# A change to a kernel

A Trainium2 kernel in raw Bass. Each change is traced through the code before it is run; then its result is given, and at the end why.

## The inputs

From the reference program:

~~~python
kernel_name = 'mk_conv_preact_d4_conv_nhwc128_46fb7a'
~~~

The reference program's inputs, by name, type and shape:

~~~text
x: float32 [16, 64, 64, 128]
L0_conv_w_qkv: float32 [128, 384]
L0_conv_w_out: float32 [128, 128]
L0_conv_b_out: float32 [128]
L0_conv_g_ln: float32 [128]
L0_conv_b_ln: float32 [128]
L1_conv_w1: float32 [128, 128, 16, 2]
L1_conv_w2: float32 [128, 128, 16, 2]
L1_conv_ff_w0: float32 [128, 512]
L1_conv_ff_b0: float32 [512]
L1_conv_ff_w1: float32 [512, 128]
L1_conv_ff_b1: float32 [128]
L1_conv_ln_g: float32 [128]
L1_conv_ln_b: float32 [128]
L2_conv_in_proj_w: float32 [512, 128]
L2_conv_conv_w: float32 [256, 1, 3, 3]
L2_conv_conv_b: float32 [256]
L2_conv_x_proj_w: float32 [4, 40, 256]
L2_conv_dt_proj_w: float32 [4, 256, 8]
L2_conv_dt_proj_b: float32 [4, 256]
L2_conv_A_logs: float32 [1024, 16]
L2_conv_Ds: float32 [1024]
L2_conv_norm_g: float32 [256]
L2_conv_norm_b: float32 [256]
L2_conv_out_proj_w: float32 [128, 256]
L3_conv_w1: float32 [4, 32, 32]
L3_conv_dw: float32 [3, 3, 1, 128]
L3_conv_in_proj_w: float32 [256, 128]
L3_conv_conv1d_w: float32 [128, 3]
L3_conv_conv1d_b: float32 [128]
L3_conv_x_proj_w: float32 [24, 128]
L3_conv_dt_proj_w: float32 [128, 8]
L3_conv_dt_proj_b: float32 [128]
L3_conv_A_log: float32 [128, 8]
L3_conv_D_param: float32 [128]
L3_conv_out_proj_w: float32 [128, 128]
L3_conv_gamma: float32 [128]
L3_conv_beta: float32 [128]
L3_conv_w2: float32 [4, 32, 32]
L3_conv_wout: float32 [4, 32, 32]
~~~

## The kernel

This version passes the check below. Parts that the changes do not touch are left out, as marked.

~~~python
import numpy as np
import concourse.bass as bass
from concourse import mybir
from contextlib import ExitStack
LAYERS = 4
P = 128
HW = 64
L = HW * HW
NT = 512
NCH = L // NT
ROWS = NT // HW
PW = HW + 2
MODES = 16
HEADS, DH = 4, 32
KDIR = 4
SN = 16
SN3 = 8
RANK = 8
GROUPS = 32
def shape_constants():
# ... lines 21 to 39 left out
    m1 = np.zeros((P, 1)); m1[32:96] = -1
    m2 = np.zeros((P, 1)); m2[64:96] = -1
    return np.concatenate([eye, cen, ones, grp, head, fw.reshape(P, 64), fh.reshape(P, 64),
                           fi.reshape(P, 256), onehot, m1, m2], 1).astype(f)
CONST_COLS = {}
# ... lines 45 to 50 left out
def program(nc, x_in, consts, d, out):
# ... lines 52 to 56 left out
    with ctx:
        def sb(name, cols, dt=fp32):
# ... lines 59 to 69 left out
        BIG1 = sb("BIG1", 2 * L + 8)
        BIG2 = sb("BIG2", 2 * L)
        WORK = sb("WORK", 15360)
        CST = sb("CST", NCONST)
# ... lines 74 to 76 left out
        XP2 = sb("XP2", KDIR * 2 * 104); DTW2 = sb("DTW2", KDIR * 2 * P)
        DTB2 = sb("DTB2", KDIR * 2); AN2 = sb("AN2", KDIR * 2 * SN)
        TAP3 = sb("TAP3", 9 * P); TAPU3 = sb("TAPU3", 3 * P)
        WZ3 = sb("WZ3", P); XP3 = sb("XP3", 104); DTW3 = sb("DTW3", P); DTB3 = sb("DTB3", 1)
        AN3 = sb("AN3", SN3); WO3 = sb("WO3", P); W23 = sb("W23", P); WOUT3 = sb("WOUT3", P)
        SEL = sb("SEL", 32 * P, bf16)
        VEC = sb("VEC", 40)
        SM = sb("SM", 32)
        GST = sb("GST", NCH * 6)
        HST2 = sb("HST2", 2 * SN); HST3 = sb("HST3", SN3)
# ... lines 87 to 89 left out
        vec = {n: VEC[:, i:i + 1] for i, n in enumerate(names)}
        vcol = {n: i for i, n in enumerate(names)}
        cst = {n: CST[:, a:b] for n, (a, b) in CONST_COLS.items()}
        EYE = cst["eye"]
        PS = ctx.enter_context(nc.psum_tensor("PS", [P, 8, NT], fp32))
        def bank(i):
            return PS[:, i, :]
        XNF = XN[:, 0:L]
# ... lines 98 to 103 left out
        def ch(j, w=NT):
            return slice(j * w, (j + 1) * w)
        KC = BIG1[:, 0:L]
        KT = BIG1[:, L:2 * L]
        VT = WORK[:, 0:L]
        QT = WORK[:, L:2 * L]
        QC = WORK[:, 2 * L:3 * L]
# ... lines 111 to 113 left out
        T0 = 3 * L
        SQ = [WORK[:, T0 + NT * i:T0 + NT * (i + 1)] for i in range(2)]
        RS = [WORK[:, T0 + NT * i:T0 + NT * (i + 1)] for i in (2, 3)]
        LV = WORK[:, T0 + 4 * NT:T0 + 5 * NT]
        SPEC = BIG2[:, :].rearrange("p (x y r o) -> p x y r o", x=2, y=MODES, r=2)
        HF = BIG1[:, 0:L]
        XT = [WORK[:, NT * i:NT * (i + 1)] for i in range(2)]
        S1 = [a.rearrange("p (y b m) -> p y b m", y=MODES, b=3)
              for a in (BIG1[:, L:L + 3 * 1024], WORK[:, 1024:4096])]
        FS = [WORK[:, L + 2048 * i:L + 2048 * (i + 1)] for i in range(2)]
        FT = [WORK[:, 2 * L + 2048 * i:2 * L + 2048 * (i + 1)] for i in range(2)]
# ... lines 125 to 133 stand in the diff
                    at_col[0] += n
                    return WORK[:, at_col[0] - n:at_col[0]]
                s.A = [XN[:, w * i:w * (i + 1)] for i in range(4)]
                order = [n % 5 for n in range(15)] + [5] if states == 16 else list(range(states))
# ... lines 138 to 151 stand in the diff
                s.dt_raw = sample_sem(tag + "_dt_raw")
                s.softplus = sample_sem(tag + "_softplus")
                s.dt_steps = sample_sem(tag + "_dt_steps")
                s.dt_made = sample_sem(tag + "_dt_made")
                s.du_ready = sample_sem(tag + "_du_ready")
                s.b_bcast = sample_sem(tag + "_b_bcast")
                s.b_copied = sample_sem(tag + "_b_copied")
                s.c_bcast = sample_sem(tag + "_c_bcast")
                s.decay = sample_sem(tag + "_decay")
                s.drive = sample_sem(tag + "_drive")
                s.scanned = sample_sem(tag + "_scanned")
                s.carried = sample_sem(tag + "_carried")
# ... lines 164 to 169 stand in the diff
                    return v.rearrange("p (d l) -> p d l", l=L)[:, :, bass.ds(pos * NT, NT)]
                return v.rearrange("p (d h w) -> p d w h", h=HW, w=HW)[:, :, bass.ds(pos * ROWS, ROWS), :]
            def like(s, ap, k):
                if k % 2 == 0:
                    return ap.rearrange("p (d l) -> p d l", l=NT)
                return ap.rearrange("p (d w h) -> p d w h", w=ROWS, h=HW)
            def position(s, k, c):
                return c if k < 2 else c * -1 + (NCH - 1)
            def chunks(s, e, body):
# ... lines 179 to 191 stand in the diff
                return
            e.wait_ge(s, v)
        BD1, WU3 = BIG1[:, 2 * P:3 * P], BIG1[:, 3 * P:4 * P]
        Z2 = BIG1[:, :2 * L].rearrange("p (d l) -> p d l", l=L)
        Y2 = BIG2[:, :].rearrange("p (d l) -> p d l", l=L)
        Q2 = [WORK[:, 1024 * i:1024 * (i + 1)].rearrange("p (d l) -> p d l", l=NT) for i in range(2)]
        R2 = [WORK[:, 2048 + NT * i:2048 + NT * (i + 1)] for i in range(2)]
        LV2 = WORK[:, 3072:3584]
# ... lines 200 to 205 stand in the diff
        act_setup = sem("act_setup"); pe_setup = sem("pe_setup"); vec_ready = sem("vec_ready")
        sample_done = sem("sample_done"); next_sample = sem("next_sample")
        x_loaded = sample_sem("x_loaded"); spec_loaded = sample_sem("spec_loaded"); x_stored = sample_sem("x_stored")
# ... lines 209 to 230 left out
        c3_done = sample_sem("c3_done"); c3_act = sample_sem("c3_act"); u3_proj = sample_sem("u3_proj")
        u3_act = sample_sem("u3_act"); g3_gated = sample_sem("g3_gated"); g3_fused = sample_sem("g3_fused")
        g3_out = sample_sem("g3_out"); pad3 = sample_sem("pad3"); z3_proj = sample_sem("z3_proj"); z3_act = sample_sem("z3_act")
        block = ctx.enter_context(nc.Block())
        w3 = lambda ap, **k: ap.rearrange("p (a b) -> p a b", **k)
        XP2v = XP2[:, :].rearrange("p (k d c) -> p k d c", k=KDIR, d=2)
        LOADS = [(CST[:, :], consts), (VEC[:, 0:len(names)], d["vecs"]), (WK[:, :], d["wk"]), (WQV[:, :], d["wqv"]),
                 (WO0[:, :], d["wo0"]), (FW0[:, :], d["ffw0"]), (w3(FW1[:, :], a=4), d["ffw1"]),
                 (BIG1[:, 0:2 * P], d["inpx"]), (WZ2[:, :], d["inpz"]),
                 (TAP2[:, :], d["cw2"].partition_broadcast(P)), (WO2[:, :], d["wo2"]),
                 (DTW2[96:96 + RANK, :], d["dtw2"]), (DTB2[:, :], d["dtb2"]), (AN2[:, :], d["al2"]),
                 (TAP3[:, :], d["dw3"].partition_broadcast(P)), (WU3, d["inpu3"]), (WZ3[:, :], d["inpz3"]),
                 (TAPU3[:, :], d["cw3"].partition_broadcast(P)), (DTW3[96:96 + RANK, :], d["dtw3"]),
                 (DTB3[:, :], d["dtb3"]), (AN3[:, :], d["al3"]), (WO3[:, :], d["wo3"]), (XP3[:, 96:104], d["xdt3"])]
# ... lines 245 to 248 left out
        BLOCKS += [(XP3[:, 32 * r:32 * r + 2 * SN3], d["xbc3"]) for r in range(3)]
        NLOADS = 16 * (len(LOADS) + len(BLOCKS))
        @block.sync
        def _(e):
# ... lines 253 to 258 left out
            with e.Fori(0, B) as b:
                e.dma_start(X[:, :], x_in[bass.ds(b, 1), :, :].rearrange("o p l -> (o p) l")).then_inc(x_loaded, 16)
                e.dma_start(BIG2[:, 0:L], d["spec1"]).then_inc(spec_loaded, 16)
                e.dma_start(BIG2[:, L:2 * L], d["spec2"]).then_inc(spec_loaded, 16)
# ... lines 263 to 272 left out
        @block.gpsimd
        def _(e):
# ... lines 275 to 293 stand in the diff
                            after(e, S.du_ready, 1, k, c, 1)
# ... lines 295 to 310 stand in the diff
                nc.gpsimd.memset(XN3[:, PW - 1, :], 0.0).then_inc(frame_zero, 1)
                edge = XN[:, PW - 1:PW - 1 + (PW - 1) * PW].rearrange("p (h w) -> p h w", w=PW)[:, :, 0:2]
                e.wait_ge(frame_zero, done + 2)
                nc.gpsimd.memset(edge, 0.0).then_inc(frame_zero, 1)
            with e.Fori(0, B) as b:
                if LAYERS > 2:
                    e.wait_ge(gn_stats, 3)
                    frame(0)
                    scan(S2)
                    e.wait_ge(S2.y_taken, KDIR * NCH)
# ... lines 321 to 324 left out
                        nc.gpsimd.tensor_tensor(Y2[:, :, ch(j)], Y2[:, :, ch(j)], Z2[:, :, ch(j)], MUL).then_inc(y_gated, 1)
                if LAYERS > 3:
# ... lines 327 to 332 stand in the diff
                        e.wait_ge(z3_act, NCH)
                        nc.gpsimd.tensor_tensor(Y3[:, ch(j)], Y3[:, ch(j)], Z3[:, ch(j)], MUL).then_inc(g3_gated, 1)
# ... lines 335 to 337 left out
        def _(e):
            def mm(o, w, r, start=True, stop=True):
                return nc.tensor.matmul(o, w, r, start=start, stop=stop)
            def group_norm(layer):
                e.wait_ge(gn_stats, layer + 1)
                mm(bank(7)[:, 0:1], cst["grp"], SM[:, 0:1]).then_inc(gn_mean, 1)
                e.wait_ge(gn_var, layer + 1)
                mm(bank(7)[:, 1:2], cst["grp"], SM[:, 4:5]).then_inc(gn_gvar, 1)
                e.wait_ge(xn_ready, 2 * layer + 2)
            def tail(layer, project):
                base = NCH * min(layer, 2)
                def variance(j):
# ... lines 350 to 352 left out
                    mm(bank(2 + j % 2), cst["ones"], SQ[j % 2]).then_inc(t_var, 1)
# ... lines 354 to 360 left out
            def block0():
                for j in range(NCH):
                    if j >= 2:
                        e.wait_ge(k_copied, j - 1)
                    mm(bank(j % 2), WK[:, :], XNF[:, ch(j)]).then_inc(k_proj, 1)
# ... lines 366 to 396 left out
                mm(bank(6)[:, P:2 * P], CT, WO0[:, :]).then_inc(m2_made, 1)
# ... lines 398 to 400 left out
            def block1():
# ... lines 402 to 427 left out
                for x in range(2):
                    for q in range(4):
# ... lines 430 to 434 left out
                        for i in range(4):
                            y = 4 * q + i
                            o = bank(4 + q % 2)[:, ch(i, P)]
                            mm(o, SPEC[:, x, y, 0, :], S1[x][:, y, 1:3, :].rearrange("p b m -> p (b m)"), True, False)
                            r = mm(o, SPEC[:, x, y, 1, :], S1[x][:, y, 0:2, :].rearrange("p b m -> p (b m)"), False, True)
# ... lines 440 to 449 left out
                for x in range(2):
                    for j in range(NCH):
# ... lines 452 to 455 left out
                        for i in range(2):
                            r = mm(bank(2 + j % 2)[:, 256 * i:256 * (i + 1)], FT[x][:, ch(2 * j + i, P)], cst["fi"])
                        r.then_inc(f_inv, 1)
                e.wait_ge(f_sum, 2 * NCH)
                def hidden(j):
                    for f in range(4):
                        if j:
                            e.wait_ge((h_reluA, h_reluV)[f // 2], 2 * (j - 1) + f % 2 + 1)
                        mm(bank(4 + f), FW0[:, ch(f, P)], HF[:, ch(j)]).then_inc(h_proj, 1)
                def project(j):
# ... lines 466 to 470 left out
                    e.wait_ge(h_reluV, 2 * j + 2)
                    for f in range(4):
# ... lines 473 to 484 stand in the diff
                        .then_inc(S.rows_ready, 1)
                def steps(k, c, h):
                    after(e, S.split_cast, 4, k, c, 2)
                    if h == 0:
                        after(e, S.softplus, 6 * w, k, c, 0)
                    else:
# ... lines 491 to 504 stand in the diff
                            if n + ahead < N:
                                f(k, c, par, n + ahead)
                            elif nxt:
                                f(*nxt, 1 - par, n + ahead - N)
                        after(e, S.weighed, N, k, c, n + 1)
                        if n == 0:
                            after(e, S.y_taken, 1, k, c, 0)
# ... lines 512 to 525 stand in the diff
                bcast_c(0, 0, 0, 1)
                bcast_b(0, 0, 0, 2)
                bcast_b(0, 0, 0, 3)
                bcast_b(0, 0, 0, 4)
                S.chunks(e, body)
            def block2():
                e.wait_ge(frame_zero, 3)
                for j in range(NCH):
                    for h in range(2):
# ... lines 535 to 537 left out
                        for t in range(9):
                            r = mm(bank(c % 4), TAP2[:, 256 * t + P * h:256 * t + P * (h + 1)], xn_tap(j, t), t == 0, t == 8)
                        r.then_inc(conv_done, 1)
                e.wait_ge(conv_act, 2 * NCH)
                scan(S2)
                e.wait_ge(S2.y_taken, KDIR * NCH)
                for j in range(NCH):
                    for h in range(2):
# ... lines 546 to 549 left out
                        mm(bank(4 + h), WZ2[:, ch(h, P)], xn_mid(j)).then_inc(z_proj, 1)
                def mean(j):
                    if j >= 2:
                        e.wait_ge(y_cent, j - 1)
                    mm(bank(j % 2), cst["ones"], Y2[:, 0, ch(j)], True, False)
                    mm(bank(j % 2), cst["ones"], Y2[:, 1, ch(j)], False, True).then_inc(y_mean, 1)
                def variance(j):
# ... lines 557 to 559 left out
                    mm(bank(2 + j % 2), cst["ones"], Q2[j % 2][:, 0, :], True, False)
                    mm(bank(2 + j % 2), cst["ones"], Q2[j % 2][:, 1, :], False, True).then_inc(y_var, 1)
                def project(j):
# ... lines 563 to 565 left out
                    mm(bank(6 + j % 2), WO2[:, 0:P], Y2[:, 0, ch(j)], True, False)
                    mm(bank(6 + j % 2), WO2[:, P:2 * P], Y2[:, 1, ch(j)], False, True).then_inc(y_out, 1)
# ... lines 568 to 571 left out
                    variance(j)
                    if j:
                        project(j - 1)
# ... lines 575 to 602 stand in the diff
                    e.wait_ge(g3_gated, j + 1)
                    return mm(bank(j % 2), WO3[:, :], Y3[:, ch(j)])
                e.wait_ge(S3.y_taken, NCH)
                tail(2, project)
                for j in range(NCH):
# ... lines 608 to 610 left out
                    mm(bank(4 + j % 2), WOUT3[:, :], Y3[:, ch(j)]).then_inc(g3_out, 1)
            e.wait_ge(weights_in, NLOADS)
            e.wait_ge(vec_setup, 1)
            mm(bank(7)[:, 0:1], cst["cen"], vec["b_out"])
            mm(bank(7)[:, 1:2], cst["cen"], vec["ffb1"]).then_inc(pe_setup, 1)
            e.wait_ge(vec_ready, 1)
            with e.Fori(0, B) as b:
                for layer, run in enumerate((block0, block1, block2, block3)[:LAYERS]):
# ... lines 619 to 622 left out
        def _(e):
            chain = [0]
            chain_sem = [act_setup]
            def act(o, i, f, **k):
                return nc.scalar.activation(o, i, f, **k)
# ... lines 628 to 631 left out
            def group_norm(layer):
                e.wait_ge(gn_gvar, layer + 1)
                link(act(SM[:, 6:7], bank(7)[:, 1:2], ACT.Ln, bias=vec["eps"]))
                act(SM[:, 7:8], SM[:, 6:7], ACT.Exp, scale=-0.5).then_inc(gn_rstd, 1)
            def tail(layer, bias):
                base = NCH * layer
                def rstd(j):
# ... lines 639 to 644 left out
                    act(RS[j % 2], LV, ACT.Exp, scale=-0.5).then_inc(t_rstd, 1)
                for j in range(NCH):
# ... lines 647 to 649 left out
                    act(SQ[j % 2], bank(j % 2), ACT.Square, bias=bias).then_inc(t_sq, 1)
# ... lines 651 to 653 left out
            def block0():
                for j in range(NCH):
                    e.wait_ge(k_proj, j + 1)
                    act(KC[:, ch(j)], bank(j % 2), ACT.Copy).then_inc(k_copied, 1)
                for g in range(2 * NCH):
                    e.wait_ge(q_shifted, g + 1)
                    act(w3(VT[:, ch(g, 256)], a=2), w3(bank(2 + g % 4), a=2)[:, :, P:2 * P], ACT.Copy).then_inc(v_copied, 1)
                e.wait_ge(k_shift, 1)
                e.wait_ge(k_copied, NCH)
                act(KC, KC, ACT.Exp, bias=KMX[:, 9:10], accum_out=KMX[:, 10:11]).then_inc(k_exp, 1)
                for i in range(4):
                    e.wait_ge(q_shifted, 4 * i + 4)
                    act(QT[:, ch(i, 1024)], QT[:, ch(i, 1024)], ACT.Exp).then_inc(q_exp, 1)
                for g in range(NCH):
                    e.wait_ge(qT_made, g + 1)
                    act(QC[:, ch(g)], bank(2 + g % 2), ACT.Copy).then_inc(qT_copied, 1)
                tail(0, vec["b_out_c"])
            def block1():
                def spectra(x, q):
# ... lines 673 to 680 left out
                    act(o, ps, ACT.Copy, scale=-1.0).then_inc(f_specn, 1)
# ... lines 682 to 684 left out
                for x in range(2):
                    for q in range(4):
# ... lines 687 to 689 left out
                        act(o, w3(bank(4 + q % 2), a=8), ACT.Copy).then_inc(f_mixc, 1)
                for x in range(2):
                    for q in range(4):
                        e.wait_ge(f_mixT, 4 * x + q + 1)
                        act(FT[x][:, ch(q)], bank(q % 2), ACT.Copy).then_inc(f_mixTc, 1)
                def relu(j):
                    for f in range(2):
# ... lines 697 to 699 left out
                        act(H1[j % 2][:, ch(f)], bank(4 + f), ACT.Relu, bias=vec[f"ffb0_{f}"]).then_inc(h_reluA, 1)
                base = NCH
                def square(j):
# ... lines 703 to 705 left out
                    act(SQ[j % 2], bank(j % 2), ACT.Square, bias=vec["ffb1_c"]).then_inc(t_sq, 1)
                def rstd(j):
# ... lines 708 to 710 left out
                    link(act(LV, bank(2 + j % 2), ACT.Ln, bias=vec["eps"]))
                    if j >= 2:
                        e.wait_ge(x_added, base + j - 1)
                    act(RS[j % 2], LV, ACT.Exp, scale=-0.5).then_inc(t_rstd, 1)
                relu(0)
                for j in range(NCH):
                    if j + 1 < NCH:
                        relu(j + 1)
                    square(j)
# ... lines 720 to 737 stand in the diff
                    if part == 0:
                        after(e, S.dt_raw, w, k, c, h + 1)
                        after(e, S.dt_steps, 2 * w, k, c, 2 * h)
                        act(S.TA, bank(7 - h), ACT.Abs, bias=bias).then_inc(S.softplus, 1)
                        own(1)
                        act(S.E, S.TA, ACT.Exp, scale=-1.0).then_inc(S.softplus, 1)
                    elif part == 1:
                        own(2)
                        act(S.TA, S.E, ACT.Square, bias=vec["series"], scale=3 ** -0.5).then_inc(S.softplus, 1)
                        act(S.MK, S.E, ACT.Relu, bias=vec["edge"], scale=-1.0).then_inc(S.softplus, 1)
# ... lines 748 to 756 stand in the diff
                    act(S.Bs[n % 4], bank(4 + n % 2), ACT.Copy).then_inc(S.b_copied, 1)
                def body(k, c, par, prv, nxt):
                    for n in range(N):
                        if n + 2 < N:
# ... lines 761 to 788 stand in the diff
            def exp_and_log():
                e.preload_act_table_set("natural_log_exp_and_others")
            def block2():
                for j in range(NCH):
                    for h in range(2):
                        c = 2 * j + h
                        e.wait_ge(conv_done, c + 1)
                        act(BIG1[:, h * L + j * NT:h * L + (j + 1) * NT], bank(c % 4), ACT.Silu,
                            bias=vec[f"cb{h}"]).then_inc(conv_act, 1)
                exp_and_log()
                e.wait_ge(conv_act, 2 * NCH)
                scan(S2)
                e.wait_ge(S2.du_ready, KDIR * NCH)
                for j in range(NCH):
                    for h in range(2):
                        e.wait_ge(z_proj, 2 * j + h + 1)
                        act(Z2[:, h, ch(j)], bank(4 + h), ACT.Silu).then_inc(z_act, 1)
                exp_and_log()
# ... lines 807 to 811 left out
                def rstd(j):
# ... lines 813 to 815 left out
                    link(act(LV2, bank(2 + j % 2), ACT.Ln, bias=vec["eps"], scale=0.5))
                    if j >= 2:
                        e.wait_ge(y_norm, j - 1)
                    act(R2[j % 2], LV2, ACT.Exp, scale=-0.5).then_inc(y_rstd, 1)
                square(0)
                for j in range(NCH):
                    if j + 1 < NCH:
# ... lines 823 to 841 stand in the diff
                    e.wait_ge(t_var, base + j + 1)
                    if base + j:
                        e.wait_ge(t_rstd, base + j)
                    link(act(LV, bank(2 + j % 2), ACT.Ln, bias=vec["eps"]))
                    if j >= 2:
                        e.wait_ge(g3_fused, j - 1)
                    act(RS[j % 2], LV, ACT.Exp, scale=-0.5).then_inc(t_rstd, 1)
# ... lines 849 to 856 left out
            exp_and_log()
            e.wait_ge(weights_in, NLOADS)
            for t in (AN2, AN3):
                link(act(t[:, :], t[:, :], ACT.Exp))
                link(act(t[:, :], t[:, :], ACT.Copy, scale=-1.0))
            with e.Fori(0, B) as b:
                chain[0], chain_sem[0] = 0, act_chain
                for layer, run in enumerate((block0, block1, block2, block3)[:LAYERS]):
# ... lines 865 to 869 left out
        def _(e):
# ... lines 871 to 901 left out
            def tail(layer, bias, g, b):
                for j in range(NCH):
                    e.wait_ge(t_rstd, NCH * layer + j + 1)
                    t = RS[j % 2]
                    V.scalar_tensor_tensor(t, bank(j % 2), bias, t, ADD, MUL).then_inc(t_norm, 1)
# ... lines 907 to 909 left out
            def block0():
# ... lines 911 to 934 left out
                V.tensor_tensor(CT, bank(6)[:, 0:P], cst["head"], MUL).then_inc(ctx_masked, 1)
# ... lines 936 to 940 left out
            def block1():
# ... lines 942 to 974 left out
                def relu(j):
                    for f in range(2, 4):
# ... lines 977 to 979 left out
                        V.tensor_scalar(H1[j % 2][:, ch(f)], bank(4 + f), vec[f"ffb0_{f}"], 0.0, ADD, MAX).then_inc(h_reluV, 1)
                relu(0)
                for j in range(NCH):
# ... lines 983 to 985 left out
                    t = RS[j % 2]
                    V.scalar_tensor_tensor(t, bank(j % 2), vec["ffb1_c"], t, ADD, MUL).then_inc(t_norm, 1)
# ... lines 988 to 999 stand in the diff
                    V.scalar_tensor_tensor(S.TA, S.TA, 13.0 / 16, S.E, ADD, MUL).then_inc(S.dt_steps, 1)
# ... lines 1001 to 1006 stand in the diff
                    y = S.cols(BIG2, S.y0, k, pos)
                    if k == 0:
                        u = S.cols(BIG1, S.u0, k, pos)
                        for h in range(w):
                            dd = vec[f"Dt{h}" if w == 2 else "Dp3"]
# ... lines 1012 to 1020 left out
                def states(k, c, n):
                    after(e, S.decay, N, k, c, n + 1)
                    after(e, S.drive, N, k, c, n + 1)
                    after(e, S.carried, N, k, c, n + 1 - N)
                    q = S.Bq[n]
                    for h in range(w):
                        a, b = S.A[n % 4][:, ch(h)], q[:, ch(h)]
# ... lines 1028 to 1030 left out
                        r = V.tensor_tensor_scan(b, a, b, 0.0 if first else S.HST[:, w * n + h:w * n + h + 1], MUL, ADD)
                    r.then_inc(S.scanned, 1)
                def body(k, c, par, prv, nxt):
                    rev = k >= 2
                    for n in range(N):
                        q = S.Bq[n]
                        after(e, S.scanned, N, k, c, n + 1)
                        last = 0 if rev else NT - 1
                        ends = q.rearrange("p (d l) -> p d l", l=NT)[:, :, last]
                        if isinstance(c, int) and c == NCH - 1:
                            V.memset(S.HST[:, w * n:w * n + w], 0.0).then_inc(S.carried, 1)
                        else:
                            V.tensor_copy(S.HST[:, w * n:w * n + w], ends).then_inc(S.carried, 1)
                        if n + 1 < N:
                            states(k, c, n + 1)
                        elif nxt:
                            states(*nxt, 0)
                        after(e, S.c_bcast, N, k, c, n + 1)
                        after(e, S.carried, N, k, c, n + 1)
                        qv = q.rearrange("p (d l) -> p d l", l=NT)
                        V.tensor_tensor(qv, qv, bank(2 + n % 2).unsqueeze(1).to_broadcast([P, w, NT]), MUL)\
# ... lines 1052 to 1067 stand in the diff
            def block2():
                scan(S2)
                normalise(2, xn_again)
                e.wait_ge(S2.y_taken, KDIR * NCH)
# ... lines 1072 to 1081 left out
                for j in range(NCH):
# ... lines 1083 to 1087 left out
                    link(V.tensor_tensor(y, y, R2[j % 2].unsqueeze(1).to_broadcast([P, 2, NT]), MUL))
                    for h in range(2):
                        r = V.tensor_scalar(Y2[:, h, ch(j)], Y2[:, h, ch(j)], vec[f"ng{h}"], vec[f"nb{h}"], MUL, ADD)
                    r.then_inc(y_norm, 1)
                    if j:
# ... lines 1093 to 1098 stand in the diff
                    t = RS[j % 2]
                    V.tensor_tensor(t, bank(j % 2), t, MUL).then_inc(t_norm, 1)
                    e.wait_ge(t_norm, 2 * NCH + j + 1)
                    link(V.tensor_scalar(t, t, vec["gam3"], vec["bet3"], MUL, ADD))
                    e.wait_ge(z3_act, 2 * NCH)
# ... lines 1104 to 1114 left out
            V.tensor_copy(w3(SEL[:, :], a=32), cst["onehot"].unsqueeze(2).to_broadcast([P, 32, P]))
            for h in range(2):
                link(V.tensor_tensor(vec[f"Dt{h}"], vec[f"D{h}"], vec[f"D{h + 2}"], ADD))
                link(V.tensor_tensor(vec[f"Dt{h}"], vec[f"Dt{h}"], vec[f"D{h + 4}"], ADD))
                link(V.tensor_tensor(vec[f"Dt{h}"], vec[f"Dt{h}"], vec[f"D{h + 6}"], ADD))
            for t, wt, n in ((TAP2, BIG1[:, 0:256], 9), (TAP3, BD1, 9), (TAPU3, WU3, 3)):
# ... lines 1121 to 1123 left out
            link(V.tensor_copy(vec["b_out_c"], bank(7)[:, 0:1]))
            V.tensor_copy(vec["ffb1_c"], bank(7)[:, 1:2]).then_inc(vec_ready, 1)
            e.wait_ge(vec_ready, 1)
            with e.Fori(0, B) as b:
                chain[0], chain_sem[0] = 0, dve_chain
                for layer, run in enumerate((block0, block1, block2, block3)[:LAYERS]):
# ... lines 1130 to 1133 left out
def kernel(**inputs):
# ... lines 1135 to 1139 left out
    col = lambda v: v.reshape(P, 1)
# ... lines 1141 to 1143 left out
    cols = [a["L0_conv_b_out"], fill(0), a["L0_conv_g_ln"], a["L0_conv_b_ln"], a["L1_conv_ff_b1"], fill(0),
# ... lines 1145 to 1148 left out
    xp = a["L2_conv_x_proj_w"].reshape(KDIR, RANK + 2 * SN, 2, P).transpose(3, 0, 2, 1)
    xp3 = a["L3_conv_x_proj_w"].T
    ip2, ip3 = a["L2_conv_in_proj_w"].T, a["L3_conv_in_proj_w"].T
    halves = lambda w: w.reshape(*w.shape[:-1], 2, P)
# ... lines 1153 to 1183 left out
~~~

## The check

Each version is built for the chip and then run in the instruction-level simulator with its race detector on. The run must end, and the outputs must be finite and agree with the reference within bounds. A version can fail by a data race, a semaphore race, a deadlock, NaN or inf, wrong values, a read of memory that it has not written, or a refusal by the build. The simulator fills memory that was never written with NaN and refuses most reads of bytes that still belong to an earlier tile.

## Change 1, to the kernel above

~~~diff
--- before.py
+++ after.py
@@ -125,9 +125,10 @@
         H1 = [WORK[:, 2048 * i:2048 * (i + 1)] for i in range(2)]
         TB = [sb(f"TB{i}", NT, bf16) for i in range(2)]
         class Scan:
-            def __init__(s, tag, halves, states, dirs, at, u0, y0, xp, dtw, dtb, an, hst, d0):
-                s.tag, s.halves, s.states, s.dirs = tag, halves, states, dirs
-                (s.p_xp, s.p_c1, s.p_r1, s.p_c2, s.p_r2, s.p_c3, s.p_dt, s.p_sp, s.p_cb, s.p_sum, s.p_du) = at
+            def __init__(s, tag, halves, states, dirs, at, u0, y0, xp, dtw, dtb, an, hst):
+                s.halves, s.states, s.dirs, s.ahead = halves, states, dirs, not at
+                if at:
+                    (s.p_xp, s.p_c1, s.p_r1, s.p_c2, s.p_r2, s.p_c3, s.p_dt, s.p_sp, s.p_cb, s.p_sum, s.p_du) = at
                 w = halves * NT
                 at_col = [0]
                 def take(n):
@@ -138,14 +139,15 @@
                 bufs = [take(w) for _ in range(max(order) + 1)]
                 s.Bq = [bufs[i] for i in order]
                 s.back = [next(m for m in range(1, states + 1) if order[n - m] == order[n]) for n in range(states)]
-                s.DT = [take(w) for _ in range(2)]
-                s.DU = [take(w) for _ in range(2)]
+                s.DT = take(L) if s.ahead else [take(w) for _ in range(2)]
+                s.DU = BIG2[:, y0:y0 + L] if s.ahead else [take(w) for _ in range(2)]
+                s.TB = take(L // 2).bitcast(bf16) if s.ahead else [t[:, :] for t in TB]
                 s.Bs = [take(NT) for _ in range(4)]
                 s.R = take(NT)
                 s.LE = take(w)
                 s.TA, s.E, s.MK = (take(NT) for _ in range(3))
                 s.u0, s.y0 = u0, y0
-                s.XP, s.DTW, s.DTB, s.AN, s.HST, s.D = xp, dtw, dtb, an, hst, d0
+                s.XP, s.DTW, s.DTB, s.AN, s.HST = xp, dtw, dtb, an, hst
                 s.rows_ready = sample_sem(tag + "_rows_ready")
                 s.split_cast = sample_sem(tag + "_split_cast")
                 s.split_rest = sample_sem(tag + "_split_rest")
@@ -164,6 +166,8 @@
                 s.weighed = sample_sem(tag + "_weighed")
                 s.summed = sample_sem(tag + "_summed")
                 s.y_taken = sample_sem(tag + "_y_taken")
+            def of(s, buf, c, par):
+                return buf[:, c * NT:(c + 1) * NT] if s.ahead else buf[par]
             def cols(s, big, start, k, pos):
                 v = big[:, start:start + s.halves * L]
                 if k % 2 == 0:
@@ -179,13 +183,17 @@
                 def pair(k, c, before, after):
                     body(k, c, 0, before, (k, c + 1))
                     body(k, c + 1, 1, (k, c), after)
+                if s.ahead:
+                    for c in range(0, NCH, 2):
+                        pair(0, c, (0, c - 1) if c else None, (0, c + 2) if c + 2 < NCH else None)
+                    return
                 for k in range(s.dirs):
                     pair(k, 0, (k - 1, NCH - 1) if k else None, (k, 2))
                     with e.Fori(1, NCH // 2 - 1) as i:
                         pair(k, 2 * i, (k, 2 * i - 1), (k, 2 * i + 2))
                     pair(k, NCH - 2, (k, NCH - 3), (k + 1, 0) if k + 1 < s.dirs else None)
-        S2 = Scan("s2", 2, SN, KDIR, (0, 5, 3, 7, 5, 9, 3, (7, 11), (8, 11), (11, 14), 15), 0, 0, XP2, DTW2, DTB2, AN2, HST2, None)
-        S3 = Scan("s3", 1, SN3, 1, (0, 3, 2, 4, 3, 5, 2, (4,), (5,), (7,), 7), L + 4, 0, XP3, DTW3, DTB3, AN3, HST3, None)
+        S2 = Scan("s2", 2, SN, KDIR, (0, 5, 3, 7, 5, 9, 3, (7, 11), (8, 11), (11, 14), 15), 0, 0, XP2, DTW2, DTB2, AN2, HST2)
+        S3 = Scan("s3", 1, SN3, 1, None, L + 4, 0, XP3, DTW3, DTB3, AN3, HST3)
         def after(e, s, per_chunk, k, c, off):
             v = c * per_chunk + (k * NCH * per_chunk + off)
             if isinstance(v, int) and v <= 0:
@@ -200,6 +208,7 @@
         X1 = BIG1[:, 0:L + 2]
         X2G = BIG1[:, 0:L]
         U3 = BIG1[:, L + 4:2 * L + 4]
+        GROUPS3 = [(0, 1, 2), (3, 4), (5, 6), (7,)]
         Y3 = BIG2[:, 0:L]
         Z3 = BIG2[:, L:2 * L]
         weights_in = sem("weights_in"); zeroed = sem("zeroed"); vec_setup = sem("vec_setup")
@@ -275,19 +284,24 @@
             for t in (BD1, W23, WOUT3):
                 nc.gpsimd.memset(t[:, :], 0.0).then_inc(zeroed, 1)
             nc.gpsimd.memset(XP3[:, 0:96], 0.0).then_inc(zeroed, 1)
-            def scan(S):
+            def steps_of(S):
                 w, N = S.halves, S.states
                 def sum_dt(k, c, par, h):
                     after(e, S.dt_steps, 2 * w, k, c, 2 * h + 2)
                     after(e, S.softplus, 6 * w, k, c, 6 * h + 6)
-                    dt = S.DT[par][:, ch(h)]
+                    dt = S.of(S.DT, c, par)[:, ch(h)]
                     nc.gpsimd.tensor_tensor(dt, dt, S.LE[:, ch(h)], ADD).then_inc(S.dt_made, 1)
                 def make_du(k, c, par):
                     after(e, S.dt_made, w, k, c, w)
-                    after(e, S.drive, N, k, c, -N)
+                    if not S.ahead:
+                        after(e, S.drive, N, k, c, -N)
                     pos = S.position(k, c)
-                    nc.gpsimd.tensor_tensor(S.like(S.DU[par], k), S.like(S.DT[par], k), S.cols(BIG1, S.u0, k, pos),
+                    nc.gpsimd.tensor_tensor(S.like(S.of(S.DU, c, par), k), S.like(S.of(S.DT, c, par), k), S.cols(BIG1, S.u0, k, pos),
                                             MUL).then_inc(S.du_ready, 1)
+                return sum_dt, make_du
+            def scan(S):
+                w, N = S.halves, S.states
+                sum_dt, make_du = steps_of(S)
                 def body(k, c, par, prv, nxt):
                     for n in range(N):
                         if n == 0:
@@ -295,16 +309,19 @@
                         after(e, S.b_copied, N, k, c, n + 1)
                         after(e, S.summed, N, k, c, n + 1 - S.back[n])
                         q = S.Bq[n].rearrange("p (d l) -> p d l", l=NT)
-                        u = S.DU[par].rearrange("p (d l) -> p d l", l=NT)
+                        u = S.of(S.DU, c, par).rearrange("p (d l) -> p d l", l=NT)
                         nc.gpsimd.tensor_tensor(q, u, S.Bs[n % 4].unsqueeze(1).to_broadcast([P, w, NT]),
                                                 MUL).then_inc(S.drive, 1)
-                        if nxt and n in S.p_sum:
+                        if S.ahead or not nxt:
+                            continue
+                        if n in S.p_sum:
                             sum_dt(*nxt, 1 - par, S.p_sum.index(n))
-                        if nxt and n == S.p_du:
+                        if n == S.p_du:
                             make_du(*nxt, 1 - par)
-                for h in range(w):
-                    sum_dt(0, 0, 0, h)
-                make_du(0, 0, 0)
+                if not S.ahead:
+                    for h in range(w):
+                        sum_dt(0, 0, 0, h)
+                    make_du(0, 0, 0)
                 S.chunks(e, body)
             def frame(done):
                 nc.gpsimd.memset(XN3[:, 0, :], 0.0).then_inc(frame_zero, 1)
@@ -327,6 +344,10 @@
                     e.wait_ge(y_gated, NCH)
                     e.wait_ge(y_out, NCH)
                     nc.gpsimd.memset(X1[:, 0:2], 0.0).then_inc(pad3, 1)
+                    sum_dt, make_du = steps_of(S3)
+                    for c in range(NCH):
+                        sum_dt(0, c, 0, 0)
+                        make_du(0, c, 0)
                     scan(S3)
                     for j in range(NCH):
                         e.wait_ge(S3.y_taken, j + 1)
@@ -473,12 +494,13 @@
                         r = mm(bank(j % 2), FW1[:, ch(f, P)], H1[j % 2][:, ch(f)], f == 0, f == 3)
                     return r
                 tail(1, project)
-            def scan(S):
+            def steps_of(S):
                 w, N = S.halves, S.states
                 def rows(k, c, h):
                     if h == 0:
                         after(e, S.split_rest, 2, k, c, 0)
-                        after(e, S.softplus, 6 * w, k, c, 0)
+                        if w == 2:
+                            after(e, S.softplus, 6 * w, k, c, 0)
                     src = S.cols(BIG1, S.u0, k, S.position(k, c))
                     wt = S.XP[:, 104 * (w * k + h):104 * (w * k + h + 1)]
                     mm(S.like(bank(6), k)[0:104, 0] if k % 2 else bank(6)[0:104, :], wt, src[:, h], h == 0, h == w - 1)\
@@ -491,14 +513,18 @@
                         after(e, S.split_rest, 2, k, c, 1)
                     mm(bank(7 - h), S.DTW[96:96 + RANK, P * (w * k + h):P * (w * k + h + 1)], S.R[96:96 + RANK, :])\
                         .then_inc(S.dt_raw, 1)
+                return rows, steps
+            def scan(S):
+                w, N = S.halves, S.states
+                rows, steps = steps_of(S)
                 def bcast_b(k, c, par, n):
                     after(e, S.split_cast, 4, k, c, 4)
                     after(e, S.b_copied, N, k, c, n - 1)
-                    mm(bank(4 + n % 2), SEL[0:96, ch(n, P)], TB[par][0:96, :]).then_inc(S.b_bcast, 1)
+                    mm(bank(4 + n % 2), SEL[0:96, ch(n, P)], S.of(S.TB, c, par)[0:96, :]).then_inc(S.b_bcast, 1)
                 def bcast_c(k, c, par, n):
                     after(e, S.split_cast, 4, k, c, 4)
                     after(e, S.weighed, N, k, c, n - 1)
-                    mm(bank(2 + n % 2), SEL[0:96, ch(N + n, P)], TB[par][0:96, :]).then_inc(S.c_bcast, 1)
+                    mm(bank(2 + n % 2), SEL[0:96, ch(N + n, P)], S.of(S.TB, c, par)[0:96, :]).then_inc(S.c_bcast, 1)
                 def body(k, c, par, prv, nxt):
                     for n in range(N):
                         for f, ahead in ((bcast_b, 5), (bcast_c, 2)):
@@ -512,14 +538,17 @@
                         for h in range(w):
                             r = mm(bank(h), EYE, S.Bq[n][:, ch(h)], n == 0, n == N - 1)
                         r.then_inc(S.summed, 1)
-                        if nxt and 0 <= n - S.p_xp < w:
+                        if S.ahead or not nxt:
+                            continue
+                        if 0 <= n - S.p_xp < w:
                             rows(*nxt, n - S.p_xp)
-                        if nxt and 0 <= n - S.p_dt < w:
+                        if 0 <= n - S.p_dt < w:
                             steps(*nxt, n - S.p_dt)
-                for h in range(w):
-                    rows(0, 0, h)
-                for h in range(w):
-                    steps(0, 0, h)
+                if not S.ahead:
+                    for h in range(w):
+                        rows(0, 0, h)
+                    for h in range(w):
+                        steps(0, 0, h)
                 bcast_b(0, 0, 0, 0)
                 bcast_b(0, 0, 0, 1)
                 bcast_c(0, 0, 0, 0)
@@ -575,28 +604,44 @@
                 project(NCH - 1)
             def block3():
                 e.wait_ge(frame_zero, 6)
-                for j in range(NCH):
-                    if j >= 2:
+                rows, steps = steps_of(S3)
+                def taps(j, some):
+                    if j >= 2 and some[0] == 0:
                         e.wait_ge(c3_act, j - 1)
-                    for t in range(9):
+                    for t in some:
                         r = mm(bank(j % 2), TAP3[:, ch(t, P)], xn_tap(j, t), t == 0, t == 8)
-                    r.then_inc(c3_done, 1)
+                    return r
                 e.wait_ge(pad3, 1)
-                for j in range(NCH):
-                    e.wait_ge(c3_act, j + 1)
-                    if j >= 2:
-                        e.wait_ge(u3_act, j - 1)
-                    for t in range(3):
-                        r = mm(bank(2 + j % 2), TAPU3[:, ch(t, P)], X1[:, NT * j + t:NT * j + t + NT], t == 0, t == 2)
-                    r.then_inc(u3_proj, 1)
-                for j in range(NCH):
-                    if j >= 2:
-                        e.wait_ge(z3_act, j - 1)
-                    mm(bank(4 + j % 2), WZ3[:, :], X1[:, NT * j + 2:NT * j + 2 + NT]).then_inc(z3_proj, 1)
+                todo = []
+                for group in GROUPS3:
+                    for j in group:
+                        taps(j, range(0, 5))
+                        if todo:
+                            todo.pop(0)()
+                        taps(j, range(5, 9)).then_inc(c3_done, 1)
+                        if todo:
+                            todo.pop(0)()
+                    while todo:
+                        todo.pop(0)()
+                    for j in group:
+                        e.wait_ge(c3_act, j + 1)
+                        if j >= 2:
+                            e.wait_ge(u3_act, j - 1)
+                        for t in range(3):
+                            r = mm(bank(2 + j % 2), TAPU3[:, ch(t, P)], X1[:, NT * j + t:NT * j + t + NT], t == 0, t == 2)
+                        r.then_inc(u3_proj, 1)
+                        if j >= 2:
+                            e.wait_ge(z3_act, j - 1)
+                        mm(bank(4 + j % 2), WZ3[:, :], X1[:, NT * j + 2:NT * j + 2 + NT]).then_inc(z3_proj, 1)
+                    for j in group:
+                        todo += [lambda j=j: (e.wait_ge(u3_act, j + 1), rows(0, j, 0)), lambda j=j: steps(0, j, 0)]
                 e.wait_ge(u3_act, NCH)
                 for j in range(NCH):
                     e.wait_ge(z3_act, NCH if j < 2 else NCH + j - 1)
                     mm(bank(4 + j % 2), W23[:, :], xn_mid(j)).then_inc(z3_proj, 1)
+                    if j == 1:
+                        todo.pop(0)()
+                todo.pop(0)()
                 e.wait_ge(z3_act, 2 * NCH)
                 scan(S3)
                 def project(j):
@@ -720,18 +765,19 @@
                     if j:
                         rstd(j - 1)
                 rstd(NCH - 1)
-            def scan(S):
+            def steps_of(S):
                 w, N = S.halves, S.states
                 def split(k, c, par, part):
                     if part == 0:
                         after(e, S.rows_ready, w, k, c, w)
-                        after(e, S.b_bcast, N, k, c, -N)
-                        after(e, S.c_bcast, N, k, c, -N)
-                        act(TB[par][0:96, :], bank(6)[0:96, :], ACT.Copy).then_inc(S.split_cast, 1)
+                        if not S.ahead:
+                            after(e, S.b_bcast, N, k, c, -N)
+                            after(e, S.c_bcast, N, k, c, -N)
+                        act(S.of(S.TB, c, par)[0:96, :], bank(6)[0:96, :], ACT.Copy).then_inc(S.split_cast, 1)
                         act(S.R[96:96 + RANK, :], bank(6)[96:96 + RANK, :], ACT.Copy).then_inc(S.split_cast, 1)
                     else:
                         after(e, S.split_rest, 2, k, c, part)
-                        act(TB[par][0:96, :], S.R[0:96, :], ACT.Copy).then_inc(S.split_cast, 1)
+                        act(S.of(S.TB, c, par)[0:96, :], S.R[0:96, :], ACT.Copy).then_inc(S.split_cast, 1)
                 def softplus(k, c, par, h, part):
                     own = lambda i: after(e, S.softplus, 6 * w, k, c, 6 * h + i)
                     bias = S.DTB[:, w * k + h:w * k + h + 1]
@@ -748,9 +794,14 @@
                     else:
                         after(e, S.dt_made, w, k, c, 0)
                         act(S.LE[:, ch(h)], S.E, ACT.Ln, bias=vec["one"]).then_inc(S.softplus, 1)
-                        after(e, S.decay, N, k, c, -N)
-                        after(e, S.du_ready, 1, k, c, -1)
-                        act(S.DT[par][:, ch(h)], bank(7 - h), ACT.Relu, bias=bias).then_inc(S.softplus, 1)
+                        if not S.ahead:
+                            after(e, S.decay, N, k, c, -N)
+                            after(e, S.du_ready, 1, k, c, -1)
+                        act(S.of(S.DT, c, par)[:, ch(h)], bank(7 - h), ACT.Relu, bias=bias).then_inc(S.softplus, 1)
+                return split, softplus
+            def scan(S):
+                w, N = S.halves, S.states
+                split, softplus = steps_of(S)
                 def copy_b(k, c, n):
                     after(e, S.b_bcast, N, k, c, n + 1)
                     after(e, S.drive, N, k, c, n - 3)
@@ -761,28 +812,24 @@
                             copy_b(k, c, n + 2)
                         elif nxt:
                             copy_b(*nxt, n + 2 - N)
-                        if nxt and n == S.p_c1:
-                            split(*nxt, 1 - par, 0)
-                        if nxt and n == S.p_c2:
-                            split(*nxt, 1 - par, 1)
-                        if nxt and n == S.p_c3:
-                            split(*nxt, 1 - par, 2)
+                        if nxt and not S.ahead and n in (S.p_c1, S.p_c2, S.p_c3):
+                            split(*nxt, 1 - par, (S.p_c1, S.p_c2, S.p_c3).index(n))
                         if n == 0:
                             after(e, S.dt_made, w, k, c, w)
                         after(e, S.scanned, N, k, c, n - 3)
                         for h in range(w):
                             col = (w * k + h) * N + n
-                            r = act(S.A[n % 4][:, ch(h)], S.DT[par][:, ch(h)], ACT.Exp, scale=S.AN[:, col:col + 1])
+                            r = act(S.A[n % 4][:, ch(h)], S.of(S.DT, c, par)[:, ch(h)], ACT.Exp, scale=S.AN[:, col:col + 1])
                         r.then_inc(S.decay, 1)
-                        for h, start in enumerate(S.p_sp):
+                        for h, start in enumerate(() if S.ahead else S.p_sp):
                             if nxt and 0 <= n - start < 3:
                                 softplus(*nxt, 1 - par, h, n - start)
-                split(0, 0, 0, 0)
-                split(0, 0, 0, 1)
-                split(0, 0, 0, 2)
-                for h in range(w):
+                if not S.ahead:
                     for part in range(3):
-                        softplus(0, 0, 0, h, part)
+                        split(0, 0, 0, part)
+                    for h in range(w):
+                        for part in range(3):
+                            softplus(0, 0, 0, h, part)
                 copy_b(0, 0, 0)
                 copy_b(0, 0, 1)
                 S.chunks(e, body)
@@ -823,19 +870,31 @@
                         square(j + 1)
                     rstd(j)
             def block3():
-                for j in range(NCH):
-                    e.wait_ge(c3_done, j + 1)
-                    act(X1[:, 2 + j * NT:2 + (j + 1) * NT], bank(j % 2), ACT.Silu).then_inc(c3_act, 1)
-                for j in range(NCH):
-                    e.wait_ge(u3_proj, j + 1)
-                    act(U3[:, ch(j)], bank(2 + j % 2), ACT.Silu, bias=vec["cb3"]).then_inc(u3_act, 1)
-                for j in range(NCH):
-                    e.wait_ge(z3_proj, j + 1)
-                    act(Z3[:, ch(j)], bank(4 + j % 2), ACT.Silu).then_inc(z3_act, 1)
+                split, softplus = steps_of(S3)
+                def steps(j):
+                    for part in range(3):
+                        split(0, j, 0, part)
+                    for part in range(3):
+                        softplus(0, j, 0, 0, part)
+                for group in GROUPS3:
+                    for j in group:
+                        e.wait_ge(c3_done, j + 1)
+                        act(X1[:, 2 + j * NT:2 + (j + 1) * NT], bank(j % 2), ACT.Silu).then_inc(c3_act, 1)
+                    for j in group:
+                        e.wait_ge(u3_proj, j + 1)
+                        act(U3[:, ch(j)], bank(2 + j % 2), ACT.Silu, bias=vec["cb3"]).then_inc(u3_act, 1)
+                        e.wait_ge(z3_proj, j + 1)
+                        act(Z3[:, ch(j)], bank(4 + j % 2), ACT.Silu).then_inc(z3_act, 1)
+                    if group[-1] < NCH - 1:
+                        exp_and_log()
+                        for j in group:
+                            steps(j)
                 for j in range(NCH):
                     e.wait_ge(z3_proj, NCH + j + 1)
                     act(X2G[:, ch(j)], bank(4 + j % 2), ACT.Silu).then_inc(z3_act, 1)
                 exp_and_log()
+                for j in GROUPS3[-1]:
+                    steps(j)
                 scan(S3)
                 base = 2 * NCH
                 def rstd(j):
@@ -988,12 +1047,12 @@
                     e.wait_ge(t_norm, NCH + j + 1)
                     link(V.tensor_scalar(t, t, vec["g1"], vec["b1"], MUL, ADD))
                     V.tensor_tensor(X[:, ch(j)], X[:, ch(j)], t, ADD).then_inc(x_added, 1)
-            def scan(S):
+            def steps_of(S):
                 w, N = S.halves, S.states
                 def rest(k, c, par, part):
                     after(e, S.split_cast, 4, k, c, 3 if part else 1)
                     src = bank(6)[0:96, :] if part == 0 else S.R[0:96, :]
-                    V.scalar_tensor_tensor(S.R[0:96, :], TB[par][0:96, :], cst["m1" if part == 0 else "m2"][0:96, :],
+                    V.scalar_tensor_tensor(S.R[0:96, :], S.of(S.TB, c, par)[0:96, :], cst["m1" if part == 0 else "m2"][0:96, :],
                                            src, MUL, ADD).then_inc(S.split_rest, 1)
                 def log_small(k, c, h):
                     after(e, S.softplus, 6 * w, k, c, 6 * h + 5)
@@ -1001,6 +1060,10 @@
                     after(e, S.dt_steps, 2 * w, k, c, 2 * h + 1)
                     V.memset(SM[:, 12:13], 0.0)
                     V.copy_predicated(S.LE[:, ch(h)], S.MK.bitcast(mybir.dt.uint32), S.TA).then_inc(S.dt_steps, 1)
+                return rest, log_small
+            def scan(S):
+                w, N = S.halves, S.states
+                rest, log_small = steps_of(S)
                 def take_y(k, c):
                     after(e, S.summed, N, k, c, N)
                     pos = S.position(k, c)
@@ -1052,16 +1115,19 @@
                             .then_inc(S.weighed, 1)
                         if n == 0 and prv:
                             take_y(*prv)
-                        if nxt and n == S.p_r1:
+                        if S.ahead or not nxt:
+                            continue
+                        if n == S.p_r1:
                             rest(*nxt, 1 - par, 0)
-                        if nxt and n == S.p_r2:
+                        if n == S.p_r2:
                             rest(*nxt, 1 - par, 1)
-                        if nxt and n in S.p_cb:
+                        if n in S.p_cb:
                             log_small(*nxt, S.p_cb.index(n))
-                rest(0, 0, 0, 0)
-                rest(0, 0, 0, 1)
-                for h in range(w):
-                    log_small(0, 0, h)
+                if not S.ahead:
+                    rest(0, 0, 0, 0)
+                    rest(0, 0, 0, 1)
+                    for h in range(w):
+                        log_small(0, 0, h)
                 states(0, 0, 0)
                 S.chunks(e, body)
                 take_y(S.dirs - 1, NCH - 1)
@@ -1093,6 +1159,11 @@
                         add(j - 1)
                 add(NCH - 1)
             def block3():
+                rest, log_small = steps_of(S3)
+                for j in range(NCH):
+                    rest(0, j, 0, 0)
+                    rest(0, j, 0, 1)
+                    log_small(0, j, 0)
                 scan(S3)
                 for j in range(NCH):
                     e.wait_ge(t_rstd, 2 * NCH + j + 1)
~~~

### Trace

1. Hunks in order.
- `Scan.__init__`: `at` may be None (`s.ahead`). S3 gets DT of L columns, DU in `BIG2[:, y0:y0+L]`, and bf16 TB in WORK; `tag` and `d0` are no longer stored.
- `of`, `chunks`: chunk slices, and eight unrolled chunks for S3.
- `GROUPS3` is added.
- Pool: `steps_of`; `sum_dt`/`make_du` for all eight chunks before `scan(S3)`.
- PE: `rows` waits on softplus only for w == 2; block3 interleaves taps (banks 0,1), u3 (2,3), z3 (4,5), rows (6), steps (7).
- ACT: split/softplus move into block3 by group; the decay, du_ready, b_bcast and c_bcast waits go for S3.
- DVE: `rest` and `log_small` for all chunks precede `scan(S3)`.

2. Space and overlap in WORK. With w = 512: eight Bq buffers 0–4096, DT 4096–8192, TB 8192–10240 (2048 fp32 columns = 4096 bf16 = 8 × 512), Bs to 12288, R to 12800, LE to 13312, TA, E, MK to 14848. The tile has 15360 columns. Tail buffers SQ, RS, LV (12288–14848) overlap R to MK. Does the tail write early? PE reaches `tail(2, project)` only after `S3.y_taken` 8, so the last R or MK use is over.

3. DU shares its bytes with Y3. `take_y` writes chunk c after `after(e, S.summed, N, k, c, N)`, value 8c+8. Every drive of chunk c feeds a scan, then an EYE matmul, so each read of DU chunk c precedes that count. Chunk c+1 of DU occupies other columns. Before Pool's first make_du, `e.wait_ge(y_gated, NCH)` and `e.wait_ge(y_out, NCH)` put the old Y2 users behind. Z3 occupies L:2L, disjoint.

4. Removed softplus wait in `rows`. What did it protect? softplus reads `bank(7 - h)`; with w == 2, h = 1 is bank 6, which rows writes. With w == 1 only bank 7 is read. Bank 6 of chunk c is read by two ACT copies and `rest` part 0. rows(c+1) waits split_rest ≥ 2c+2; the second rest waits split_cast ≥ 4c+3, and the third cast follows both bank 6 copies on ACT, a strict FIFO engine by the Trainium skill (PSUM page). All three reads are over.

5. R between chunks. steps(c) reads `R[96:104]`; ACT rewrites it in split(c+1), after softplus(c) waited dt_raw ≥ c+1, so that read is finished. `R[0:96]` is rewritten by rest(c+1,0) at split_cast ≥ 4c+5, past both ACT reads at 4c+3 and 4c+4. TB has a slice per chunk, which covers the dropped bcast waits.

6. Bank 7, LE, TA, E, MK. steps(c) waits softplus ≥ 6c, past the Relu read of chunk c−1. Abs waits dt_steps ≥ 2c, past DVE's reads of TA, E and MK. LE's Ln waits dt_made ≥ c, past Pool's sum. DT has a slice per chunk, so dropping decay −N loses nothing; the du_ready −1 wait likewise guarded only slot reuse.

7. Do the queues lock? First trip: PE taps 0 and 1 run free, tap 2 waits c3_act 1. Then u3/z3 for 0, 1; at j = 2, u3_act 1 and z3_act 1 come from ACT's pairwise loop. ACT then enters steps(0), needing rows_ready 1. PE in group (3,4): taps(3) first half waits c3_act 2, already met, then rows(0). After the second half, steps(0) waits split_cast 2, which ACT gives.

8. Middle trip. taps(4) waits c3_act 3, met before steps(0). rows(1) waits split_rest 2; steps(1) waits split_cast 6 and softplus 6. softplus(0) needs dt_raw 1 only, and softplus(1) part 2 needs dt_made 1, which Pool gives after dt_steps 2 and softplus 6. The drain loop issues rows(2), steps(2) before PE waits c3_act 4, which ACT gives only after steps(2). This is the tight point: draining first is what frees ACT.

9. Last trips. Group (5,6): taps(5) needs c3_act 4, taps(6) needs 5, both given before ACT's steps(3); all four queued items are popped in this group. Group (7): taps(7) needs c3_act 6, given before steps(5); rows(5), steps(5) pop, rows(6), steps(6) drain; then c3_act 8. The final ACT group skips steps(7). W23 at j = 2 waits z3_act 9. rows(7) goes after j = 1 and needs only u3_act 8 and split_rest 14. PE's steps(7) waits split_cast 30 after the W23 loop; ACT reaches split(7) after its eight X2G writes, whose z3_proj 16 is already issued. No cycle.

10. X1 while PE reads it. u3 of j = 2 reads columns 1024–1538; the next group's chunk 3 is written from 1538. Chunk 0 of X2G waits z3_proj 9, after every X1 matmul on PE, whose matmuls complete in program order. U3 begins at L+4, outside X2G.

11. Interleaved accumulation. taps(j) stops after t = 4 and other matmuls intervene. Could a start clear its bits? By the Trainium skill (PSUM page) a first matmul clears only its own 2 KiB bank; the inserted ones use banks 6 and 7. taps 3 and 4 hold banks 1 and 0 separately.

12. Scan entry. Pool finishes eight sums and DUs before its drives. ACT ends steps(7) before copy_b; PE reaches bcast_b after z3_act 16, so banks 4,5 are read out; u3_act 8 frees 2,3 and c3_act 8 frees 0,1. decay waits dt_made c+1 and drive waits du_ready c+1. `chunks` passes (0,c−1) and (0,c+2) as integers; chunk 7 gets nxt None and the HST memset, and `take_y(0, 7)` closes.

13. Names and legality. Every printed `S.p_*` use is behind `S.ahead` or `not S.ahead`. `bitcast(bf16)` narrows fp32 columns at aligned offset 8192; whether the builder widens the last dimension is not shown, and `S.MK.bitcast` is of equal size, so a small doubt stays. TB rows 0–96 are written before each SEL matmul, which waits split_cast 4c+4. Preloading the Exp/Ln set between Silu groups repeats block2's alternation of preload, Silu and preload.

14. Forecast: no printed wait leaves a race or cycle. The riskiest new access is Y3 written over DU, closed by `after(e, S.summed, N, k, c, N)`. What remains is the builder's reading of the narrowing bitcast and the left-out lines.

Verdict before the run: it passes the check (chance of passing: 87 in 100).

### Result

The version passed the check.

## Why change 1 passed

A near version deadlocked:

~~~text
DeadlockException: Deadlock detected!
simulate(): machine quiescent with 18 timeline(s) still parked — deadlock:
  core 0 I-109: parked on SemWait { wait: SyncWait { sync_type: semaphore, id: 180, ant_name: Some("x_added"), wait_mode: sem_ge_imm, wait_value: Some(32), wait_reg: None }, receive_overhead_ns: 0 }
  core 0 I-13223: parked on SemWait { wait: SyncWait { sync_type: semaphore, id: 216, ant_name: Some("z3_proj"), wait_mode: sem_ge_imm, wait_value: Some(14), wait_reg: None }, receive_overhead_ns: 8 }
[cut]
~~~

From that version to this one:

~~~diff
--- before.py
+++ after.py
@@ -640,6 +640,7 @@
                     e.wait_ge(z3_act, NCH if j < 2 else NCH + j - 1)
                     mm(bank(4 + j % 2), W23[:, :], xn_mid(j)).then_inc(z3_proj, 1)
-                    if j in (1, 4):
+                    if j == 1:
                         todo.pop(0)()
+                todo.pop(0)()
                 e.wait_ge(z3_act, 2 * NCH)
                 scan(S3)
~~~

The tightest place is the tail of PE's `block3`. The last group leaves `rows(0, 7, 0)` and `steps(0, 7, 0)` in `todo`. `steps` opens with `after(e, S.split_cast, 4, k, c, 2)`, which is 4·7+2 = 30 for chunk 7. ACT raises that count past 28 only in `for j in GROUPS3[-1]: steps(j)`, after its X2G loop, whose last wait is `e.wait_ge(z3_proj, NCH + j + 1)` = 16. PE must therefore issue all eight W23 matmuls before it enters `steps(0, 7, 0)`. The bare `todo.pop(0)()` after the loop ensures this.

The near version popped at `j in (1, 4)`. At j = 4, `z3_proj` stands at 8+5 = 13 when PE enters the wait for 30. ACT, at X2G j = 5, needs 14. The message shows exactly that wait, `z3_proj` at 14. PE's own park is not in the printed part, so `split_cast` 30 is likely. `x_added` at 32 is downstream.

The earlier pop of `rows` is harmless: it needs `u3_act` 8 and `split_rest` 14, both of which come without the X2G loop. The deciding rule comes from the code: each queue runs in order, and these two waits would close a cycle.

On a chip. No chip run of this version is shown, and a pass in the simulator leaves that open.

The trace in hindsight. The forecast was right. Step 9 decided it: "PE's steps(7) waits split_cast 30 after the W23 loop", with "z3_proj 16 is already issued", is the order whose loss stopped the near version. Step 14 ranks Y3 over DU as the riskiest access; the near run shows that the place of the last `todo.pop(0)()` was at least as delicate. The result settles step 13's doubt about `bitcast(bf16)`: the build took it and the values agreed. Step 2's claim about the tail and step 14's close rest partly on left-out lines.

To carry over. When deferred work is interleaved into another engine's producer loop, compute the semaphore value at each insertion point and check that the engine expected to answer the deferred wait is not itself waiting for later trips of that loop.
